# A change to a kernel

A Trainium2 kernel in Tile for eight cores. Each change is traced through the code before it is run; then its result is given, and at the end why.

## The inputs

From the reference program:

~~~python
kernel_name = 'mk_sandwich_d1_jaxref_r8_8caa69'
~~~

The reference program's inputs, by name, type and shape, before any split over the cores:

~~~text
L0_attn_x: bfloat16 [16, 256, 128]
L0_attn_fw_in_w: bfloat16 [512, 128]
L0_attn_fw_conv_w: bfloat16 [256, 1, 4]
L0_attn_fw_conv_b: bfloat16 [256]
L0_attn_fw_xproj_w: bfloat16 [40, 256]
L0_attn_fw_dt_w: bfloat16 [256, 8]
L0_attn_fw_dt_b: bfloat16 [256]
L0_attn_fw_Alog: bfloat16 [256, 16]
L0_attn_fw_Dp: bfloat16 [256]
L0_attn_fw_out_w: bfloat16 [128, 256]
L0_attn_bw_in_w: bfloat16 [512, 128]
L0_attn_bw_conv_w: bfloat16 [256, 1, 4]
L0_attn_bw_conv_b: bfloat16 [256]
L0_attn_bw_xproj_w: bfloat16 [40, 256]
L0_attn_bw_dt_w: bfloat16 [256, 8]
L0_attn_bw_dt_b: bfloat16 [256]
L0_attn_bw_Alog: bfloat16 [256, 16]
L0_attn_bw_Dp: bfloat16 [256]
L0_attn_bw_out_w: bfloat16 [128, 256]
L0_attn_proj_w: bfloat16 [128, 256]
L0_attn_proj_b: bfloat16 [128]
L0_attn_ln_w: bfloat16 [128]
L0_attn_ln_b: bfloat16 [128]
L0_ffn_w1_w: bfloat16 [512, 128]
L0_ffn_w1_s: bfloat16 [512]
L0_ffn_w2_w: bfloat16 [512, 128]
L0_ffn_w2_s: bfloat16 [512]
L0_ffn_h1_w: bfloat16 [512, 512]
L0_ffn_h1_s: bfloat16 [512]
L0_ffn_h2_w: bfloat16 [512, 512]
L0_ffn_h2_s: bfloat16 [512]
L0_ffn_w3_w: bfloat16 [128, 512]
L0_ffn_w3_s: bfloat16 [128]
~~~

## The kernel

This version passes the check below.

~~~python
import numpy as np
import concourse.bass as bass
from concourse import mybir
AF = mybir.ActivationFunctionType
ALU = mybir.AluOpType
BF = mybir.dt.bfloat16
F32 = mybir.dt.float32
EPS = 1e-5
def input_shard_spec():
    return {"L0_attn_x": (("core_a", "core_b", "hbm"), None, None)}
def kernel(tc, ins, outs):
    from contextlib import ExitStack
    with ExitStack() as es:
        es.enter_context(tc.manual_schedule(engines={mybir.EngineType.Activation, mybir.EngineType.DVE, mybir.EngineType.Pool, mybir.EngineType.PE}))
        body(tc, ins, outs, es)
def body(tc, ins, outs, es):
    nc = tc.nc
    out = outs[0]
    V, S, G, T = nc.vector, nc.scalar, nc.gpsimd, nc.tensor
    A = lambda k: ins["L0_attn_" + k]
    W = lambda k: ins["L0_ffn_" + k]
    DIRS = ("fw", "bw")
    cp = es.enter_context(tc.sbuf_pool(name="cst", bufs=1))
    wp = es.enter_context(tc.sbuf_pool(name="wrk", bufs=2))
    pp = es.enter_context(tc.psum_pool(name="ps", bufs=2))
    dp = es.enter_context(tc.tile_pool(name="dr", bufs=1, space=bass.MemoryType.DRAM))
    def ct(shape, dt, name):
        return cp.tile(shape, dt, name=name)
    x = ct([128, 2, 2, 128], BF, "x")
    ident = ct([128, 128], BF, "ident")
    inw, convw, cvec, alog, xpw, dtw, outw = {}, {}, {}, {}, {}, {}, {}
    for d in DIRS:
        inw[d] = ct([128, 4, 128], BF, "inw" + d)
        convw[d] = ct([128, 2, 4], BF, "convw" + d)
        cvec[d] = ct([128, 3, 2], BF, "cvec" + d)
        xpw[d] = ct([40, 256], BF, "xpw" + d)
        dtw[d] = ct([128, 2, 8], BF, "dtw" + d)
        alog[d] = ct([128, 2, 16], BF, "alog" + d)
        outw[d] = ct([128, 256], BF, "outw" + d)
    def ld(eng, dst, src):
        eng.dma_start(out=dst, in_=src)
    def load(d, what, eng=None):
        eng = eng or nc.sync
        if what == "convw":
            ld(eng, convw[d][:], A(d + "_conv_w")[:, :, :].rearrange("(h p) o k -> p h (o k)", p=128))
        elif what == "inw":
            ld(eng, inw[d][:, 0:2], A(d + "_in_w")[0:256, :].rearrange("(b p) i -> p b i", p=128))
        elif what == "inz":
            ld(eng, inw[d][:, 2:4], A(d + "_in_w")[256:512, :].rearrange("(b p) i -> p b i", p=128))
        elif what == "alog":
            ld(eng, alog[d][:], A(d + "_Alog")[:, :].rearrange("(h p) n -> p h n", p=128))
        elif what == "xpw":
            ld(eng, xpw[d][:], A(d + "_xproj_w")[:, :])
        elif what == "dtw":
            ld(eng, dtw[d][:], A(d + "_dt_w")[:, :].rearrange("(h p) r -> p h r", p=128))
        else:
            for j, nm in enumerate(("_conv_b", "_dt_b", "_Dp")):
                ld(eng, cvec[d][:, j, :], A(d + nm)[:].rearrange("(h p) -> p h", p=128))
    spm = tc.manual_schedule(engines={mybir.EngineType.SP})
    spm.__enter__()
    load("fw", "inw", nc.scalar)
    load("fw", "convw")
    ld(nc.sync, x[:, 0], A("x")[0, :, :].rearrange("(p t) d -> p t d", t=2))
    ld(nc.sync, x[:, 1], A("x")[1, :, :].rearrange("(t p) d -> p t d", t=2))
    load("fw", "alog")
    load("fw", "xpw")
    load("fw", "dtw")
    load("fw", "cvec")
    load("bw", "convw")
    load("bw", "inw")
    load("bw", "inz")
    load("fw", "inz")
    load("bw", "xpw")
    load("bw", "dtw")
    load("bw", "cvec")
    load("bw", "alog")
    one = ct([128, 1], F32, "one")
    junk = ct([128, 1], F32, "junk")
    wz = ct([128, 256], F32, "wz")
    mhalf = ct([128, 4], F32, "mhalf")
    ones1 = ct([1, 128], BF, "ones1")
    xT = ct([128, 2, 262], BF, "xT")
    Ebw = ct([128, 4, 128, 16], BF, "Ebw")
    Ed = dp.tile([4, 128, 2048], BF, name="Ed")
    Ed2 = dp.tile([4, 128, 1024], BF, name="Ed2")
    mask = ct([128, 128, 4], BF, "mask")
    NB = 8
    dAt = [ct([128, 2, 4, 256], F32, f"dA{i}") for i in range(4)]
    dA = [dAt[i // 2][:, i % 2] for i in range(NB)]
    V.memset(one[:], 1.0)
    V.memset(wz[:], 0.0)
    V.memset(mhalf[:], -0.5)
    V.memset(xT[:, :, 0:3], 0.0)
    V.memset(xT[:, :, 259:262], 0.0)
    V.memset(ones1[:], 1.0)
    V.memset(Ebw[:, 0], 0.0)
    wzb = wz[:].bitcast(BF)
    S.activation(junk[:], one[:], AF.Exp)
    G.memset(ident[:], 0.0)
    G.affine_select(out=ident[:], in_=ident[:], compare_op=ALU.not_equal, fill=1.0, base=0,
                    pattern=[[-1, 128]], channel_multiplier=1)
    G.tensor_copy(mask[:], ident[:].unsqueeze(2).broadcast_to([128, 128, 4]))
    for a in dA:
        G.memset(a[:, :, 0:1], 0.0)
    def warm(k, n=512, tag="y"):
        for _ in range(k):
            pj = pp.tile([128, 512], F32, name="pj", tag=tag)
            T.matmul(pj[:, :n], lhsT=wzb[:, :128], rhs=wzb[:, :n], start=True, stop=True)
    def rstd_of(mv, k, nm):
        ve = wp.tile([128, k], F32, name="ve", tag="ve")
        V.tensor_scalar_add(ve[:], mv[:, :, 1], EPS)
        rs = wp.tile([128, k], F32, name="rs", tag="rs" + nm)
        G.tensor_tensor(rs[:], ve[:], mhalf[:, :k], ALU.pow)
        return rs
    def stats(srcs, nm):
        k = len(srcs)
        mv = wp.tile([128, k, 2], F32, name="mv", tag="mv" + nm)
        for i, s_ in enumerate(srcs):
            st = wp.tile([128, 6], F32, name="st", tag="st", bufs=4)
            V.bn_stats(st[:], s_)
            V.bn_aggr(mv[:, i, :], st[:])
        return mv, rstd_of(mv, k, nm)
    def tok(s, t):
        return slice(t, 256, 2) if s == 0 else slice(t * 128, (t + 1) * 128)
    dtTs = {}
    cvf, negA, WK, WZ, xpT, WcT, dks = {}, {}, {}, {}, {}, {}, {}
    def prep_a(d):
        na = ct([128, 2, 16], F32, "na" + d)
        S.activation(na[:], alog[d][:], AF.Exp)
        negA[d] = ct([128, 2, 16], F32, "negA" + d)
        G.tensor_scalar(negA[d][:], na[:], -1.0, 0.0, ALU.mult, ALU.add)
    def prep_c(d):
        cvf[d] = ct([128, 3, 2], F32, "cvf" + d)
        G.tensor_copy(cvf[d][:], cvec[d][:])
    def prep_dk(d, h, eng):
        dk = wp.tile([128, 4, 128], BF, name="dk", tag="dk")
        eng.tensor_tensor(dk[:], ident[:].unsqueeze(1).broadcast_to([128, 4, 128]),
                          convw[d][:, h, :].unsqueeze(2).broadcast_to([128, 4, 128]), ALU.mult)
        dks[d, h] = dk
    def prep_w(d, h, evac, tag):
        if d not in WK:
            WK[d] = ct([128, 2, 4, 128], BF, "WK" + d)
        pw = pp.tile([128, 4, 128], F32, name="pw", tag=tag)
        T.matmul(pw[:], lhsT=inw[d][:, h, :], rhs=dks[d, h][:], start=True, stop=True)
        evac(WK[d][:, h], pw[:])
    def prep_x0(d, e1, e2, tag="m"):
        pz = pp.tile([128, 128 + 512], BF, name="pz", tag=tag)
        for h in range(2):
            T.transpose(pz[:8, 128 + h * 128:256 + h * 128], dtw[d][:, h, :], ident[:])
        for h in range(2):
            T.transpose(pz[:, h * 40:h * 40 + 40], xpw[d][:, h * 128:(h + 1) * 128], ident[:40, :40])
        dtT = ct([8, 256], BF, "dtT" + d)
        e1(dtT[:], pz[:8, 128:384])
        xpT[d] = ct([128, 2, 40], BF, "xpT" + d)
        e2(xpT[d][:], pz[:, 0:80].rearrange("p (h c) -> p h c", h=2))
        dtTs[d] = dtT
    def prep_x1(d, tag="m"):
        dtT = dtTs[d]
        pc = pp.tile([128, 2, 256], F32, name="pc", tag=tag)
        for h in range(2):
            T.matmul(pc[:, h, :], lhsT=xpw[d][0:8, h * 128:(h + 1) * 128], rhs=dtT[:], start=True, stop=True)
        WcT[d] = ct([128, 2, 256], BF, "WcT" + d)
        return pc
    def prep_z(d, evac, tag="m"):
        pz = pp.tile([128, 2, 128], BF, name="pzz", tag=tag)
        for h in range(2):
            T.transpose(pz[:, h, :], inw[d][:, 2 + h, :], ident[:])
        WZ[d] = ct([128, 2, 128], BF, "WZ" + d)
        evac(WZ[d][:], pz[:])
    u, zs, delta, Cb, duT = {}, {}, {}, {}, {}
    def conv(d, h, tag):
        pu = pp.tile([128, 2, 256], F32, name="pu", tag=tag)
        for k in range(4):
            o = k if d == "fw" else 6 - k
            T.matmul(pu[:], lhsT=WK[d][:, h, k, :], rhs=xT[:, :, o:o + 256], start=(k == 0), stop=(k == 3))
        return pu
    def usilu(d, h, pu):
        u[d, h] = ct([128, 2, 256], BF, f"u{d}{h}")
        S.activation(u[d, h][:], pu[:], AF.Silu, bias=cvf[d][:, 0, h:h + 1])
    def zproj(d, h, tag):
        pz = pp.tile([128, 2, 256], F32, name="pzp", tag=tag)
        T.matmul(pz[:], lhsT=WZ[d][:, h, :], rhs=xT[:, :, 3:259], start=True, stop=True)
        return pz
    def zsilu(d, h, pz):
        zs[d, h] = ct([128, 2, 256], BF, f"zs{d}{h}")
        S.activation(zs[d, h][:], pz[:], AF.Silu)
    def bproj(d, tag):
        pb = pp.tile([128, 4, 16], F32, name="pb", tag=tag)
        for i in range(4):
            s, t = divmod(i, 2)
            for h in range(2):
                T.matmul(pb[:, i, :], lhsT=u[d, h][:, s, t * 128:(t + 1) * 128], rhs=xpT[d][:, h, 8:24], start=(h == 0), stop=(h == 1))
        bt = ct([128, 4, 16], BF, "bt" + d)
        V.tensor_copy(bt[:], pb[:])
        return bt
    def cproj(d, evac):
        pc = pp.tile([128, 512], F32, name="pC", tag="m")
        for h in range(2):
            T.matmul(pc[:16, :], lhsT=xpT[d][:, h, 24:40], rhs=u[d, h][:], start=(h == 0), stop=(h == 1))
        cs = ct([16, 512], BF, "cs" + d)
        evac(cs[:], pc[:16, :])
        cd = dp.tile([16, 512], BF, name="cd" + d)
        nc.sync.dma_start(out=cd[:], in_=cs[:])
        Cb[d] = ct([128, 16, 512], BF, "Cb" + d)
        return cd
    def cload(d, cd, q):
        nc.sync.dma_start(out=Cb[d][:, q * 4:q * 4 + 4, :], in_=cd[q * 4:q * 4 + 4, :].unsqueeze(0).broadcast_to([128, 4, 512]))
    def ediag(bt):
        ed = Ed[:]
        nc.sync.dma_start(out=bass.AP(ed.tensor, ed.offset, [[2064, 128], [128 * 2048, 4], [1, 16]]), in_=bt[:])
    def dproj(d, h, tag):
        pd = pp.tile([128, 512], F32, name="pd", tag=tag)
        for h2 in range(2):
            T.matmul(pd[:], lhsT=WcT[d][:, h2, h * 128:(h + 1) * 128], rhs=u[d, h2][:], start=(h2 == 0), stop=(h2 == 1))
        return pd
    def dsoft(d, h, pd):
        delta[d, h] = ct([128, 2, 256], F32, f"delta{d}{h}")
        S.activation(delta[d, h][:].rearrange("p s l -> p (s l)"), pd[:], AF.Softplus, bias=cvf[d][:, 1, h:h + 1])
    def du_mul(d, h):
        du = wp.tile([128, 2, 256], BF, name="du", tag="du", bufs=2)
        V.tensor_mul(du[:], delta[d, h][:], u[d, h][:])
        return du
    def du_tr(d, h, du, evac, tag):
        pt = pp.tile([128, 4, 128], BF, name="pt", tag=tag)
        for i in range(4):
            s, t = divmod(i, 2)
            T.transpose(pt[:, i, :], du[:, s, t * 128:(t + 1) * 128], ident[:])
        duT[d, h] = ct([128, 4, 128], BF, f"duT{d}{h}")
        evac(duT[d, h][:], pt[:])
    DpD = {}
    def prep_dp(d):
        DpD[d] = ct([128, 2, 128], BF, "DpD" + d)
        for h in range(2):
            G.tensor_scalar(DpD[d][:, h, :], ident[:], cvf[d][:, 2, h:h + 1], 0.0, ALU.mult, ALU.add)
    def table(f):
        S.activation(junk[:], one[:], f)
    VC, SC = V.tensor_copy, S.copy
    warm(7)
    def ln1_n(s):
        mv, rs = ms[s]
        xns[s] = []
        for t in range(2):
            xn = wp.tile([128, 128], BF, name="xn", tag="xn", bufs=4)
            V.tensor_scalar(xn[:], x[:, s, t, :], mv[:, t, 0:1], rs[:, t:t + 1], ALU.subtract, ALU.mult)
            xns[s].append(xn)
    def ln1_t(s):
        pT = pp.tile([128, 2, 128], BF, name="pT", tag="m")
        for t in range(2):
            T.transpose(pT[:, t, :], xns[s][t][:], ident[:])
        xns[s] = pT
    def ln1_e(s):
        pT = xns[s]
        if s == 0:
            VC(xT[:, s, 3:259].rearrange("i (p t) -> i t p", t=2), pT[:])
        else:
            VC(xT[:, s, 3:259], pT[:].rearrange("i t p -> i (t p)"))
    def conv_s(d, s, h):
        for k in range(4):
            o = k if d == "fw" else 6 - k
            T.matmul(pus[h][:, s, :], lhsT=WK[d][:, h, k, :], rhs=xT[:, s, o:o + 256], start=(k == 0), stop=(k == 3),
                     skip_group_check=True)
    prep_dk("fw", 0, V)
    prep_dk("fw", 1, G)
    ms = [stats([x[:, s, t, :] for t in range(2)], "l1") for s in range(2)]
    prep_w("fw", 0, SC, "dbu")
    prep_w("fw", 1, SC, "dbu")
    prep_a("fw")
    table(AF.Silu)
    prep_c("fw")
    prep_x0("fw", VC, VC)
    pcw = prep_x1("fw")
    SC(WcT["fw"][:], pcw[:])
    xns = {}
    ln1_n(0)
    ln1_t(0)
    ln1_n(1)
    ln1_t(1)
    ln1_e(0)
    ln1_e(1)
    pus = [pp.tile([128, 2, 256], F32, name="pu", tag="dbu") for h in range(2)]
    for h in range(2):
        for sq in range(2):
            conv_s("fw", sq, h)
    for h in range(2):
        usilu("fw", h, pus[h])
    prep_dk("bw", 0, G)
    prep_dk("bw", 1, G)
    prep_c("bw")
    prep_dp("fw")
    prep_w("bw", 0, VC, "y")
    prep_w("bw", 1, VC, "y")
    table(AF.Softplus)
    pd = [dproj("fw", 0, "m")]
    bt = bproj("fw", "y")
    pd.append(dproj("fw", 1, "dbu"))
    for h in range(2):
        dsoft("fw", h, pd[h])
    Efw = wp.tile([128, 4096], BF, name="Efw", tag="ea", bufs=1)[:].rearrange("p (q i l n) -> p q i l n", q=2, i=4, n=4)
    Efw2 = wp.tile([128, 4096], BF, name="Efw2", tag="eb", bufs=1)[:].rearrange("p (i l n) -> p i l n", i=4, n=8)
    def efw(eng, q, a=0, b=4):
        eng.tensor_tensor(Efw[:, q, :, :, a:b], mask[:, :, a:b].unsqueeze(1).broadcast_to([128, 4, 128, b - a]),
                          bt[:, :, q * 4 + a:q * 4 + b].unsqueeze(2).broadcast_to([128, 4, 128, b - a]), ALU.mult)
    for i in range(4):
        nc.sync.dma_start(out=Ed2[i], in_=Ebw[:, 0, :64, :].rearrange("p l n -> p (l n)"))
    cdf = cproj("fw", VC)
    cload("fw", cdf, 0)
    ed2 = Ed2[:]
    nc.sync.dma_start(out=bass.AP(ed2.tensor, ed2.offset, [[1032, 128], [128 * 1024, 4], [1, 8]]), in_=bt[:, :, 8:16])
    cload("fw", cdf, 1)
    nc.sync.dma_start(out=Efw2.rearrange("p i l n -> p i (l n)"), in_=Ed2[:].rearrange("i p c -> p i c"))
    cload("fw", cdf, 2)
    cload("fw", cdf, 3)
    for i in range(4):
        nc.sync.dma_start(out=Ed[i], in_=Ebw[:, 0].rearrange("p l n -> p (l n)"))
    table(AF.Exp)
    efw(G, 1)
    ex = {}
    ex["u0"] = conv("bw", 0, "m")
    du0 = du_mul("fw", 0)
    efw(V, 0)
    du_tr("fw", 0, du0, VC, "y")
    prep_dp("bw")
    for d in DIRS:
        ld(nc.sync, outw[d][:], A(d + "_out_w")[:, :])
    projw = ct([128, 256], BF, "projw")
    ld(nc.sync, projw[:], A("proj_w")[:, :])
    projb = ct([1, 128], BF, "projb")
    ld(nc.sync, projb[:], A("proj_b")[:].unsqueeze(0))
    lnwb = ct([128, 2, 128], BF, "lnwb")
    ld(nc.sync, lnwb[:, 0, :], A("ln_w")[:].unsqueeze(0).broadcast_to([128, 128]))
    ld(nc.sync, lnwb[:, 1, :], A("ln_b")[:].unsqueeze(0).broadcast_to([128, 128]))
    w12 = ct([128, 2, 4, 128], BF, "w12")
    h12 = wp.tile([128, 2, 4, 512], BF, name="h12", tag="big", bufs=1)
    w3 = ct([128, 512], BF, "w3")
    sv = ct([128, 4, 4], BF, "sv")
    s3 = ct([128, 1], BF, "s3")
    for j, nm in enumerate(("w1", "w2")):
        ld(nc.sync, w12[:, j], W(nm + "_w")[:, :].rearrange("(b p) i -> p b i", p=128))
    for j, nm in enumerate(("h1", "h2")):
        ld(nc.sync, h12[:, j], W(nm + "_w")[:, :].rearrange("(b p) i -> p b i", p=128))
    ld(nc.sync, w3[:], W("w3_w")[:, :])
    for j, nm in enumerate(("w1", "w2", "h1", "h2")):
        ld(nc.sync, sv[:, j, :], W(nm + "_s")[:].rearrange("(b p) -> p b", p=128))
    ld(nc.sync, s3[:], W("w3_s")[:].unsqueeze(1))
    spm.__exit__(None, None, None)
    prT = ct([128, 2, 128], BF, "prT")
    prS = ct([128, 128], BF, "prS")
    Wo = {}
    svf = ct([128, 4, 4], F32, "svf")
    w12T = ct([128, 2, 4, 128], BF, "w12T")
    h12T = ct([128, 2, 4, 512], BF, "h12T")
    w3T = ct([128, 4, 128], BF, "w3T")
    def wt(p4, dst, nm):
        p = pp.tile([128, 4, 128], BF, name="p" + nm, tag="m")
        for b, src in enumerate(p4):
            T.transpose(p[:, b, :], src, ident[:])
        S.copy(dst, p[:, :len(p4), :])
    def prep_pr():
        wt([projw[:, i * 128:(i + 1) * 128] for i in range(2)], prT[:], "pr")
        G.tensor_add(prS[:], prT[:, 0, :], prT[:, 1, :])
    def prep_o(i):
        d = DIRS[i]
        pw = pp.tile([128, 2, 128], F32, name="pwo", tag="m")
        for h in range(2):
            T.matmul(pw[:, h, :], lhsT=outw[d][:, h * 128:(h + 1) * 128], rhs=prT[:, i, :], start=True, stop=True)
        Wo[d] = ct([128, 2, 128], BF, "Wo" + d)
        S.copy(Wo[d][:], pw[:])
    def prep_s():
        G.tensor_copy(svf[:], sv[:])
        G.tensor_scalar(svf[:, 0, :], svf[:, 0, :], 0.5, 0.0, ALU.mult, ALU.add)
        G.tensor_tensor(svf[:, 1, :], svf[:, 1, :], svf[:, 0, :], ALU.mult)
        s3f = ct([128, 1], F32, "s3f")
        G.tensor_copy(s3f[:], s3[:])
        G.tensor_scalar(w3[:], w3[:], s3f[:], 0.0, ALU.mult, ALU.add)
        for b in range(4):
            G.tensor_scalar(w12[:, 1, b, :], w12[:, 1, b, :], svf[:, 1, b:b + 1], 0.0, ALU.mult, ALU.add)
    def ffn_w(i):
        if i < 2:
            wt([w12[:, i, b, :] for b in range(4)], w12T[:, i], "w12")
        elif i < 10:
            j, kb = divmod(i - 2, 4)
            wt([h12[:, j, b, kb * 128:(kb + 1) * 128] for b in range(4)], h12T[:, j, kb, :].rearrange("p (b o) -> p b o", b=4), "h12")
        else:
            wt([w3[:, b * 128:(b + 1) * 128] for b in range(4)], w3T[:], "w3")
    yps, yg, pbs, hhs, gs = {}, {}, {}, {}, {}
    chunks = [("fw", 0, h, c) for h in range(2) for c in range(8)] + \
             [("bw", 0, h, c) for h in range(2) for c in range(4)] + \
             [("hf", t, h, c) for t in (1, 0) for h in range(2) for c in range(2)]
    LAST = len(chunks) - 1
    def exps(i):
        d, s, h, c = chunks[i]
        a = dA[i % NB]
        if d == "fw":
            av = a.rearrange("p (s n) l -> p s n l", s=2)
            for n in range(2):
                S.activation(av[:, :, n, 1:256], delta[d, h][:, :, 1:256], AF.Exp, scale=negA[d][:, h, c * 2 + n:c * 2 + n + 1])
        else:
            if chunks[i - NB][0] == "fw":
                G.memset(a[:, :, 255:256], 0.0)
            for n in range(4):
                S.activation(a[:, n, 0:255], delta[d, h][:, s, 0:255], AF.Exp, scale=negA[d][:, h, c * 4 + n:c * 4 + n + 1])
    def pair_view(k):
        return dAt[k][:].rearrange("p u n l -> p u (n l)").rearrange("p u (n l) -> p u n l", l=128)
    def exps_pair(k):
        h, c = divmod(k, 2)
        av = pair_view(k)
        for n in range(8):
            S.activation(av[:, :, n, :], delta["bw", h][:, 1, :].rearrange("p (u l) -> p u l", u=2), AF.Exp,
                         scale=negA["bw"][:, h, c * 8 + n:c * 8 + n + 1])
        G.memset(av[:, 1, :, 127:128], 0.0)
    carry = {}
    def carry_in(k):
        av = pair_view(k)
        cy = wp.tile([128, 8], BF, name="cy", tag="cy", bufs=2)
        G.tensor_tensor(cy[:], av[:, 0, :, 127], hhs[24 + k][:].rearrange("p (n l) -> p n l", l=128)[:, :, 0], ALU.mult)
        G.memset(av[:, 0, :, 127:128], 0.0)
        carry[k] = cy
    def da_of(i):
        if i < 24:
            return dA[i % NB].rearrange("p n l -> p (n l)")
        return dAt[(i - 24) % 4][:, 1 if i < 28 else 0].rearrange("p n l -> p (n l)")
    def dbu(i, fill=True):
        d, s, h, c = chunks[i]
        if d == "fw":
            pb = pp.tile([128, 2, 2, 256], F32, name="pbu", tag="dbu")
            n0 = c * 2
            for s in range(2):
                for t in range(2):
                    e = Efw[:, n0 // 4, s * 2 + t, :, n0 % 4:n0 % 4 + 2] if n0 < 8 else Efw2[:, s * 2 + t, :, n0 - 8:n0 - 6]
                    T.matmul(pb[:, s, :, t * 128:(t + 1) * 128], lhsT=duT[d, h][:, s * 2 + t, :],
                             rhs=e.rearrange("p l n -> p n l"), start=(t == 0), stop=(t == 1), skip_group_check=True)
            pbs[i] = pb[:].rearrange("p s n l -> p (s n l)")
        elif d == "hf":
            pb = pp.tile([128, 8, 128], F32, name="pbu", tag="dbu")
            for n2 in range(2):
                n = c * 8 + n2 * 4
                T.matmul(pb[:, n2 * 4:n2 * 4 + 4, :], lhsT=duT["bw", h][:, 2 + s, :],
                         rhs=Ebw[:, 2 + s, :, n:n + 4].rearrange("p l n -> p n l"), start=True, stop=(s == 1), skip_group_check=True)
                if s == 0:
                    T.matmul(pb[:, n2 * 4:n2 * 4 + 4, 127], lhsT=ident[:], rhs=carry[i - 28][:, n2 * 4:n2 * 4 + 4],
                             start=False, stop=True, skip_group_check=True)
            pbs[i] = pb[:].rearrange("p n l -> p (n l)")
        else:
            pb = pp.tile([128, 4, 256], F32, name="pbu", tag="dbu")
            for n2 in range(2):
                n = c * 4 + n2 * 2
                for t in range(2):
                    T.matmul(pb[:, n2 * 2:n2 * 2 + 2, t * 128:(t + 1) * 128], lhsT=duT[d, h][:, s * 2 + t, :],
                             rhs=Ebw[:, s * 2 + t, :, n:n + 2].rearrange("p l n -> p n l"), start=(t == 0), stop=(t == 1),
                             skip_group_check=True)
            pbs[i] = pb[:].rearrange("p n l -> p (n l)")
    def scan(i, a=0, b=1024):
        d = chunks[i][0]
        if i not in hhs:
            hhs[i] = wp.tile([128, 1024], BF, name="hh", tag="hh", bufs=4)
        hh = hhs[i][:, a:b]
        av, bv = da_of(i)[:, a:b], pbs[i][:, a:b]
        if d == "fw":
            V.tensor_tensor_scan(hh, av, bv, 0.0, ALU.mult, ALU.add)
        else:
            V.tensor_tensor_scan(hh[:, ::-1], av[:, ::-1], bv[:, ::-1], 0.0, ALU.mult, ALU.add)
    def cmul(i, eng=None, n0=0, n1=8):
        eng = eng or G
        d, s, h, c = chunks[i]
        if i not in gs:
            gs[i] = wp.tile([128, 1024], BF, name="g", tag="g", bufs=4)
        g = gs[i][:]
        if d == "fw":
            eng.tensor_tensor(g.rearrange("p (s n l) -> p s n l", s=2, n=2), hhs[i][:].rearrange("p (s n l) -> p s n l", s=2, n=2),
                              Cb[d][:, c * 2:c * 2 + 2, :].rearrange("p n (s l) -> p s n l", s=2), ALU.mult)
        elif d == "bw":
            eng.tensor_tensor(g.rearrange("p (n l) -> p n l", n=4), hhs[i][:].rearrange("p (n l) -> p n l", n=4),
                              Cb[d][:, c * 4:c * 4 + 4, 0:256], ALU.mult)
        else:
            eng.tensor_tensor(g.rearrange("p (n l) -> p n l", n=8)[:, n0:n1, :], hhs[i][:].rearrange("p (n l) -> p n l", n=8)[:, n0:n1, :],
                              Cb["bw"][:, c * 8 + n0:c * 8 + n1, 256 + s * 128:384 + s * 128], ALU.mult)
    def yacc(i, n0=0, n1=8):
        d, s, h, c = chunks[i]
        key = (d, s, h)
        if c == 0 and n0 == 0:
            yp = yps[key] = pp.tile([128, 512], F32, name="yp", tag="y")
            if d == "fw":
                T.matmul(yp[:], lhsT=DpD[d][:, h, :], rhs=u[d, h][:], start=True, stop=False)
            elif d == "bw":
                T.matmul(yp[:, :256], lhsT=DpD[d][:, h, :], rhs=u[d, h][:, s, :], start=True, stop=False)
            else:
                T.matmul(yp[:, :128], lhsT=DpD["bw"][:, h, :], rhs=u["bw", h][:, 1, s * 128:(s + 1) * 128], start=True, stop=False)
        yp = yps[key]
        g = gs[i][:]
        if d == "fw":
            gv = g.rearrange("p (s n l) -> p s n l", s=2, n=2)
            for n in range(2):
                T.matmul(yp[:], lhsT=ident[:], rhs=gv[:, :, n, :], start=False, stop=(c == 7 and n == 1))
        elif d == "bw":
            for n in range(4):
                T.matmul(yp[:, :256], lhsT=ident[:], rhs=g[:, n * 256:(n + 1) * 256], start=False, stop=(c == 3 and n == 3))
        else:
            for n in range(n0, n1):
                T.matmul(yp[:, :128], lhsT=ident[:], rhs=g[:, n * 128:(n + 1) * 128], start=False, stop=(c == 1 and n == 7))
    def ygate(i):
        d, s, h, c = chunks[i]
        if d == "fw" and c == 7:
            yg[d, h] = ct([128, 2, 256], BF, f"yg{d}{h}")
            V.tensor_mul(yg[d, h][:], yps[d, s, h][:].rearrange("p (s l) -> p s l", s=2), zs[d, h][:])
        elif d == "bw" and c == 3:
            yg[d, s, h] = ct([128, 256], BF, f"yg{d}{s}{h}")
            V.tensor_mul(yg[d, s, h][:], yps[d, s, h][:, :256], zs[d, h][:, s, :])
        elif d == "hf" and c == 1:
            if s == 1:
                yg["bw", 1, h] = ct([128, 256], BF, f"ygb1{h}")
            V.tensor_mul(yg["bw", 1, h][:, s * 128:(s + 1) * 128], yps[d, s, h][:, :128], zs["bw", h][:, 1, s * 128:(s + 1) * 128])
    class Post:
        def __init__(self, s, ts, nm, tag):
            self.s, self.ts, self.nm, self.tag = s, ts, nm, tag
            self.k = len(ts)
            self.N = 128 * self.k
        def ps(self, shape, dt, name, tag=None):
            return pp.tile(shape, dt, name=name, tag=tag or self.tag)
        def sb(self, shape, dt, name):
            return wp.tile(shape, dt, name=name, tag=name + self.nm, bufs=1)
        def stats(self, f, nm):
            self.mv, self.rs = stats([f(i) for i in range(self.k)], nm + self.nm)
        def po_a(self, tag=None):
            s = self.s
            self.po = po = self.ps([128, self.k, 128], F32, "po", tag)
            for i, t in enumerate(self.ts):
                T.matmul(po[:, i, :], lhsT=ones1[:], rhs=projb[:], start=(i == 0), stop=False, skip_group_check=True)
                T.matmul(po[:, i, :], lhsT=xT[:, s, 3:259][:, tok(s, t)], rhs=prS[:], start=False, stop=False, skip_group_check=True)
                for h in range(2):
                    T.matmul(po[:, i, :], lhsT=yg["fw", h][:, s, tok(s, t)], rhs=Wo["fw"][:, h, :], start=False, stop=False, skip_group_check=True)
                T.matmul(po[:, i, :], lhsT=yg["bw", s, 0][:, tok(s, t)], rhs=Wo["bw"][:, 0, :], start=False, stop=False, skip_group_check=True)
        def po_b(self):
            s, po = self.s, self.po
            for i, t in enumerate(self.ts):
                T.matmul(po[:, i, :], lhsT=yg["bw", s, 1][:, tok(s, t)], rhs=Wo["bw"][:, 1, :], start=False, stop=(i == self.k - 1), skip_group_check=True)
        def ln_a(self):
            po = self.po
            self.stats(lambda i: po[:, i, :], "p1")
            self.t0 = self.sb([128, self.k, 128], F32, "t0")
            for i in range(self.k):
                V.scalar_tensor_tensor(self.t0[:, i, :], po[:, i, :], self.mv[:, i, 0:1], lnwb[:, 0, :], ALU.subtract, ALU.mult)
        def ln_b(self):
            t1 = self.t1 = self.sb([128, self.k, 128], F32, "t1")
            for i in range(self.k):
                V.scalar_tensor_tensor(t1[:, i, :], self.t0[:, i, :], self.rs[:, i:i + 1], lnwb[:, 1, :], ALU.mult, ALU.add)
            self.stats(lambda i: t1[:, i, :], "p2")
            for i in range(self.k):
                V.tensor_scalar(t1[:, i, :], t1[:, i, :], self.mv[:, i, 0:1], 0.0, ALU.subtract, ALU.add)
        def ln_c(self):
            x2 = self.x2 = self.sb([128, self.k, 128], F32, "x2")
            for i, t in enumerate(self.ts):
                V.scalar_tensor_tensor(x2[:, i, :], self.t1[:, i, :], self.rs[:, i:i + 1], x[:, self.s, t, :], ALU.mult, ALU.add)
            self.stats(lambda i: x2[:, i, :], "p3")
        def ln_d(self, evac):
            pT = self.ps([128, self.N], BF, "pT2")
            for i in range(self.k):
                xn = wp.tile([128, 128], BF, name="xn2", tag="xn", bufs=4)
                V.tensor_scalar(xn[:], self.x2[:, i, :], self.mv[:, i, 0:1], self.rs[:, i:i + 1], ALU.subtract, ALU.mult)
                T.transpose(pT[:, i * 128:(i + 1) * 128], xn[:], ident[:])
            self.xT2 = self.sb([128, self.N], BF, "xn2T")
            evac(self.xT2[:], pT[:])
            if self.s == 0:
                hb = wp.tile([128, 4096], BF, name="hba", tag="ea", bufs=1)[:, :3072]
            else:
                if "hb" not in yg:
                    yg["hb"] = wp.tile([128, 4096], BF, name="hbb", tag="eb", bufs=1)
                hb = yg["hb"][:, self.ts[0] * 2048:self.ts[0] * 2048 + 1536]
            self.hT, self.g0, self.g1 = [hb[:, a * 4 * self.N:(a + 1) * 4 * self.N].rearrange("p (j n) -> p j n", j=4) for a in range(3)]
            self.gl = {}
        def glu_mm(self, j):
            pa = self.ps([128, 2, self.N], F32, "pa")
            for i in range(2):
                T.matmul(pa[:, i, :], lhsT=w12T[:, i, j, :], rhs=self.xT2[:], start=True, stop=True)
            th = wp.tile([128, self.N], F32, name="th", tag="th" + self.nm, bufs=2)
            S.activation(th[:], pa[:, 0, :], AF.Tanh, scale=svf[:, 0, j:j + 1])
            self.gl[j] = pa, th
        def glu_v(self, j):
            pa, th = self.gl[j]
            sa = wp.tile([128, self.N], F32, name="sa", tag="sa" + self.nm, bufs=2)
            V.scalar_tensor_tensor(sa[:], th[:], 1.0, pa[:, 0, :], ALU.add, ALU.mult)
            V.tensor_mul(self.hT[:, j, :], pa[:, 1, :], sa[:])
        def hid(self, l, js):
            cur, nx = (self.hT, self.g0) if l == 0 else (self.g0, self.g1)
            for j in js:
                pg = self.ps([128, self.N], F32, "pg")
                for k in range(4):
                    T.matmul(pg[:], lhsT=h12T[:, l, k, j * 128:(j + 1) * 128], rhs=cur[:, k, :], start=(k == 0), stop=(k == 3))
                S.activation(nx[:, j, :], pg[:], AF.Gelu, scale=svf[:, 2 + l, j:j + 1])
        def fin_a(self):
            self.po = po = self.ps([128, self.k, 128], F32, "po3")
            for i in range(self.k):
                for k in range(4):
                    T.matmul(po[:, i, :], lhsT=self.g1[:, k, i * 128:(i + 1) * 128], rhs=w3T[:, k, :], start=(k == 0), stop=(k == 3))
            self.stats(lambda i: po[:, i, :], "p4")
            self.y = self.sb([128, self.k, 128], F32, "t0")
            for i in range(self.k):
                V.tensor_scalar(self.y[:, i, :], po[:, i, :], self.mv[:, i, 0:1], 0.0, ALU.subtract, ALU.add)
        def fin_b(self):
            self.ob = self.sb([128, self.N], BF, "ob")
            for i in range(self.k):
                V.scalar_tensor_tensor(self.ob[:, i * 128:(i + 1) * 128], self.y[:, i, :], self.rs[:, i:i + 1], self.x2[:, i, :], ALU.mult, ALU.add)
        def gather(self):
            s = self.s
            if "ev" not in yg:
                yg["ev"] = wp.tile([128, 4 * 8 * 128], BF, name="ev", tag="big", bufs=1)
            o = 0 if s == 0 else 2048 + self.ts[0] * 1024
            ev = yg["ev"][:, o:o + 8 * self.N].rearrange("p (r f) -> p r f", r=8)
            with tc.collective(replica_groups=[list(range(8))], shared_outs=[ev], sems=1) as cc:
                (recv,) = cc.sems
                inc = cc.remote_dma_broadcast_einops(ev, self.ob[:], remote_sem=recv, repeat="R p f -> S p R f")
                cc.wait_inc(recv, inc, acquire=[ev])
            if s == 0:
                nc.sync.dma_start(out=out[:, :, :].rearrange("(r s) (p t) d -> s p r (t d)", s=2, t=2)[0], in_=ev)
            else:
                nc.sync.dma_start(out=out[:, :, :].rearrange("(r s) (t p) d -> s t p r d", s=2, t=2)[1, self.ts[0]], in_=ev)
    P0, PU, PL = Post(0, (0, 1), "a", "m"), Post(1, (1,), "b", "m"), Post(1, (0,), "c", "dbu")
    def slot(i):
        if i == 0:
            ex["du"] = du_mul("fw", 1)
            du_tr("fw", 1, ex["du"], SC, "y")
            pcw = prep_x1("bw", "y")
            SC(WcT["bw"][:], pcw[:])
            prep_a("bw")
        elif i == 4:
            ex["z0"] = zproj("fw", 0, "y")
            table(AF.Silu)
            usilu("bw", 0, ex["u0"])
            usilu("bw", 1, ex["u1"])
            zsilu("fw", 0, ex["z0"])
        elif i == 5:
            zsilu("fw", 1, zproj("fw", 1, "m"))
            zsilu("bw", 0, zproj("bw", 0, "m"))
            zsilu("bw", 1, zproj("bw", 1, "y"))
            table(AF.Softplus)
        elif i == 7:
            for h in range(2):
                dsoft("bw", h, dproj("bw", h, "m"))
            table(AF.Exp)
        elif i == 8:
            btb = bproj("bw", "m")
            ediag(btb)
            nc.sync.dma_start(out=Ebw[:].rearrange("p i l n -> p i (l n)"), in_=Ed[:].rearrange("i p c -> p i c"))
        elif i == 9:
            cdb = cproj("bw", SC)
            for q in range(4):
                cload("bw", cdb, q)
        elif i in (10, 11):
            du_tr("bw", i - 10, du_mul("bw", i - 10), SC, "m")
            if i == 11:
                prep_s()
        elif i == 12:
            prep_pr()
        elif i in (13, 14):
            prep_o(i - 13)
        elif 15 <= i <= 24:
            ffn_w(i - 15)
        if i == 25:
            ffn_w(10)
            P0.po_a()
            P0.po_b()
            P0.ln_a()
        elif i == 26:
            P0.ln_b()
        elif i == 27:
            P0.ln_c()
            table(AF.Gelu)
        elif i == 28:
            P0.ln_d(SC)
            P0.glu_mm(0)
            P0.glu_mm(1)
        elif i == 29:
            P0.glu_v(0)
            P0.glu_v(1)
            P0.glu_mm(2)
            P0.glu_mm(3)
        elif i == 30:
            P0.glu_v(2)
            P0.glu_v(3)
            PU.po_a()
            PU.po_b()
            PU.ln_a()
            P0.hid(0, [0, 1])
        elif i == 31:
            PU.ln_b()
            P0.hid(0, [2, 3])
    ne = ny = 0
    upto = {0: 5, 1: 7, 2: 9, 3: 10, 4: 10, 5: 10, 6: 10, 7: 10}
    ne = 0
    for _ in range(3):
        exps(ne)
        ne += 1
    dbu(0)
    ex["u1"] = conv("bw", 1, "m")
    prep_z("fw", SC, "y")
    prep_z("bw", SC, "y")
    prep_x0("bw", SC, SC, "y")
    for i in range(LAST + 1):
        if i < LAST:
            dbu(i + 1)
        if i < LAST:
            scan(i)
        else:
            scan(i, 512, 1024)
            scan(i, 0, 512)
        while ne < min(upto.get(i, i + 5), 24):
            exps(ne)
            ne += 1
        if i in (17, 19, 21, 23):
            exps_pair((i - 17) // 2)
        if 25 <= i <= 28:
            carry_in(i - 25)
        if i < LAST:
            cmul(i)
        lag = 3 if i < 23 else 2
        while ny <= i - lag:
            yacc(ny)
            ygate(ny)
            ny += 1
        slot(i)
    cmul(LAST, G, 4, 8)
    cmul(LAST, V, 0, 4)
    PL.po_a("y")
    yacc(LAST - 1)
    yacc(LAST, 0, 8)
    PU.ln_c()
    ygate(LAST)
    PL.po_b()
    PL.ln_a()
    PU.ln_d(SC)
    PL.ln_b()
    for j in range(4):
        PU.glu_mm(j)
        PU.glu_v(j)
    PL.ln_c()
    P0.hid(1, [0, 1, 2, 3])
    PL.ln_d(VC)
    for j in range(4):
        PL.glu_mm(j)
        PL.glu_v(j)
    PU.hid(0, [0, 1, 2, 3])
    P0.fin_a()
    PL.hid(0, [0, 1, 2, 3])
    P0.fin_b()
    P0.gather()
    PU.hid(1, [0, 1, 2, 3])
    PL.hid(1, [0, 1, 2, 3])
    PU.fin_a()
    PU.fin_b()
    PU.gather()
    PL.fin_a()
    PL.fin_b()
    PL.gather()
~~~

## The check

Each version is built for the chip and then run in the instruction-level simulator with its race detector on. The run must end, and the outputs must be finite and agree with the reference within bounds. A version can fail by a data race, a semaphore race, a deadlock, NaN or inf, wrong values, a read of memory that it has not written, or a refusal by the build. The simulator fills memory that was never written with NaN and refuses most reads of bytes that still belong to an earlier tile. Tile gives a tile its slot at its first write; tiles of one tag take their slots in the order in which the code first writes them, while other ready work may be reordered; a deadlock over slots is found when the kernel is built.

## Change 1, to the kernel above

~~~diff
--- before.py
+++ after.py
@@ -395,8 +395,6 @@
             for n in range(2):
                 S.activation(av[:, :, n, 1:256], delta[d, h][:, :, 1:256], AF.Exp, scale=negA[d][:, h, c * 2 + n:c * 2 + n + 1])
         else:
-            if chunks[i - NB][0] == "fw":
-                G.memset(a[:, :, 255:256], 0.0)
             for n in range(4):
                 S.activation(a[:, n, 0:255], delta[d, h][:, s, 0:255], AF.Exp, scale=negA[d][:, h, c * 4 + n:c * 4 + n + 1])
     def pair_view(k):
@@ -407,7 +405,13 @@
         for n in range(8):
             S.activation(av[:, :, n, :], delta["bw", h][:, 1, :].rearrange("p (u l) -> p u l", u=2), AF.Exp,
                          scale=negA["bw"][:, h, c * 8 + n:c * 8 + n + 1])
-        G.memset(av[:, 1, :, 127:128], 0.0)
+    def resets(i):
+        if i >= 28 or chunks[i][0] == "fw":
+            return
+        if chunks[i][0] == "bw":
+            G.memset(dA[i % NB][:, :, 255:256], 0.0)
+        else:
+            G.memset(pair_view(i - 24)[:, 1, :, 127:128], 0.0)
     carry = {}
     def carry_in(k):
         av = pair_view(k)
@@ -496,7 +500,7 @@
                 T.matmul(yp[:, :256], lhsT=ident[:], rhs=g[:, n * 256:(n + 1) * 256], start=False, stop=(c == 3 and n == 3))
         else:
             for n in range(n0, n1):
-                T.matmul(yp[:, :128], lhsT=ident[:], rhs=g[:, n * 128:(n + 1) * 128], start=False, stop=(c == 1 and n == 7))
+                T.matmul(yp[:, :128], lhsT=ident[:], rhs=g[:, n * 128:(n + 1) * 128], start=False, stop=(c == 1 and n == (3 if n1 == 4 else 7) and not (n0 == 4)))
     def ygate(i):
         d, s, h, c = chunks[i]
         if d == "fw" and c == 7:
@@ -568,10 +572,15 @@
             self.hT, self.g0, self.g1 = [hb[:, a * 4 * self.N:(a + 1) * 4 * self.N].rearrange("p (j n) -> p j n", j=4) for a in range(3)]
             self.gl = {}
         def glu_mm(self, j):
-            pa = self.ps([128, 2, self.N], F32, "pa")
+            if self.N == 128:
+                if j == 0:
+                    self.pa4 = self.ps([128, 4, 2, 128], F32, "pa4", "dbu")
+                pa = self.pa4[:, j]
+            else:
+                pa = self.ps([128, 2, self.N], F32, "pa")
             for i in range(2):
                 T.matmul(pa[:, i, :], lhsT=w12T[:, i, j, :], rhs=self.xT2[:], start=True, stop=True)
-            th = wp.tile([128, self.N], F32, name="th", tag="th" + self.nm, bufs=2)
+            th = wp.tile([128, self.N], F32, name="th", tag="th" + self.nm, bufs=2 if self.k == 2 else 4)
             S.activation(th[:], pa[:, 0, :], AF.Tanh, scale=svf[:, 0, j:j + 1])
             self.gl[j] = pa, th
         def glu_v(self, j):
@@ -613,7 +622,7 @@
                 nc.sync.dma_start(out=out[:, :, :].rearrange("(r s) (p t) d -> s p r (t d)", s=2, t=2)[0], in_=ev)
             else:
                 nc.sync.dma_start(out=out[:, :, :].rearrange("(r s) (t p) d -> s t p r d", s=2, t=2)[1, self.ts[0]], in_=ev)
-    P0, PU, PL = Post(0, (0, 1), "a", "m"), Post(1, (1,), "b", "m"), Post(1, (0,), "c", "dbu")
+    P0, PU, PL = Post(0, (0, 1), "a", "m"), Post(1, (1,), "b", "m"), Post(1, (0,), "c", "y")
     def slot(i):
         if i == 0:
             ex["du"] = du_mul("fw", 1)
@@ -652,10 +661,10 @@
             prep_pr()
         elif i in (13, 14):
             prep_o(i - 13)
-        elif 15 <= i <= 24:
-            ffn_w(i - 15)
+        if 23 <= i <= 27:
+            for k in range((i - 23) * 2, min((i - 22) * 2, 11) if i < 27 else 11):
+                ffn_w(k)
         if i == 25:
-            ffn_w(10)
             P0.po_a()
             P0.po_b()
             P0.ln_a()
@@ -671,19 +680,18 @@
         elif i == 29:
             P0.glu_v(0)
             P0.glu_v(1)
+            PU.po_a()
+            PU.po_b()
+            PU.ln_a()
             P0.glu_mm(2)
             P0.glu_mm(3)
         elif i == 30:
             P0.glu_v(2)
             P0.glu_v(3)
-            PU.po_a()
-            PU.po_b()
-            PU.ln_a()
-            P0.hid(0, [0, 1])
+            PU.ln_b()
+            P0.hid(0, [0, 1, 2, 3])
         elif i == 31:
-            PU.ln_b()
-            P0.hid(0, [2, 3])
-    ne = ny = 0
+            PU.ln_c()
     upto = {0: 5, 1: 7, 2: 9, 3: 10, 4: 10, 5: 10, 6: 10, 7: 10}
     ne = 0
     for _ in range(3):
@@ -694,14 +702,22 @@
     prep_z("fw", SC, "y")
     prep_z("bw", SC, "y")
     prep_x0("bw", SC, SC, "y")
+    ny = 0
     for i in range(LAST + 1):
         if i < LAST:
             dbu(i + 1)
+        todo = []
+        while ny <= i - (3 if i < 22 else 2):
+            yacc(ny)
+            todo.append(ny)
+            ny += 1
         if i < LAST:
             scan(i)
         else:
             scan(i, 512, 1024)
+            cmul(i, G, 4, 8)
             scan(i, 0, 512)
+            cmul(i, V, 0, 4)
         while ne < min(upto.get(i, i + 5), 24):
             exps(ne)
             ne += 1
@@ -711,42 +727,45 @@
             carry_in(i - 25)
         if i < LAST:
             cmul(i)
-        lag = 3 if i < 23 else 2
-        while ny <= i - lag:
-            yacc(ny)
-            ygate(ny)
-            ny += 1
+        if i >= 14 and i + 2 < 28:
+            resets(i + 2)
+        for k in todo:
+            ygate(k)
         slot(i)
-    cmul(LAST, G, 4, 8)
-    cmul(LAST, V, 0, 4)
-    PL.po_a("y")
+    PL.po_a("m")
     yacc(LAST - 1)
-    yacc(LAST, 0, 8)
-    PU.ln_c()
+    yacc(LAST, 4, 8)
+    yacc(LAST, 0, 4)
     ygate(LAST)
     PL.po_b()
     PL.ln_a()
+    P0.hid(1, [0, 1])
     PU.ln_d(SC)
     PL.ln_b()
     for j in range(4):
         PU.glu_mm(j)
-        PU.glu_v(j)
+    PU.glu_v(0)
+    PU.glu_v(1)
+    P0.hid(1, [2, 3])
     PL.ln_c()
-    P0.hid(1, [0, 1, 2, 3])
+    PU.glu_v(2)
+    PU.glu_v(3)
     PL.ln_d(VC)
+    PU.hid(0, [0, 1])
     for j in range(4):
         PL.glu_mm(j)
+    P0.fin_a()
+    for j in range(4):
         PL.glu_v(j)
-    PU.hid(0, [0, 1, 2, 3])
-    P0.fin_a()
-    PL.hid(0, [0, 1, 2, 3])
     P0.fin_b()
     P0.gather()
+    PU.hid(0, [2, 3])
+    PL.hid(0, [0, 1, 2, 3])
     PU.hid(1, [0, 1, 2, 3])
-    PL.hid(1, [0, 1, 2, 3])
     PU.fin_a()
     PU.fin_b()
     PU.gather()
+    PL.hid(1, [0, 1, 2, 3])
     PL.fin_a()
     PL.fin_b()
     PL.gather()
~~~

### Trace

1. The diff in order:
 - `exps` and `exps_pair` lose their G memsets. A new `resets(i)` writes the same columns of `dA`.
 - `yacc` gets a new `stop` expression.
 - `glu_mm` uses one `pa4` [128,4,2,128] F32 in tag "dbu" for N == 128. `th` gets 4 buffers there.
 - `PL` moves from tag "dbu" to "y".
 - `ffn_w` moves to slots 23..27. `PU` work moves to slots 29..31.
 - The loop runs `yacc` before `scan` and `ygate` after it. The last `cmul`s move into the loop.
 - The tail is reordered, and `PL.po_a` goes to "m".

2. Is every reset column zero before its scan? At trip i, `resets(i + 2)` covers 16 at i=14 through 27 at i=25.
 - Chunk 16: `exps(16)` is issued at i=12 (`i + 5` = 17) and writes 0:255. The memset of column 255 of `dA[0]` comes at i=14, and scan 16 at i=16. The earlier reader, scan 8, precedes both.
 - Chunk 23: exps at i=19, reset of `dA[7]` at i=21, scan at i=23.
 - Pairs: `exps_pair(0..3)` run at i=17, 19, 21, 23 and the resets of 24..27 at i=22, 23, 24, 25, so each follows its pair, and scans 24..27 come later still.
 - `exps_pair(0)` overwrites `dA[0]` and `dA[1]` only after scan 17 in the same trip.
 - Chunks 28..31 use half u=0, whose column 127 `carry_in` zeroes at i=25..28. The guard `i >= 28` is therefore consistent, and no scan reads a stale decay.

3. Does `yacc` run before its `g` exists? At i=3, `yacc(0)` follows `cmul(0)`. At i=22 the lag becomes 2, so 19 and 20 run, and `cmul(20)` was issued at i=20. At i=31, `yacc(29)` runs. Tag "g" has 4 buffers: `cmul(i)` needs `yacc(i-4)`, issued by trip i-1. PE waits for earlier G work, and G for earlier scans and for the `yacc` calls just named.

4. Can tag "y" (2 slots) jam now that `yacc` precedes `ygate`? At i=22, `yacc(20)` takes a new `yp` before `ygate(19)`. The live ones are (bw,0,0) and the new one; (fw,0,1) was gated by `ygate(15)` at i=18. `yacc(24)` at i=26 needs `ygate(19)` from i=22; `yacc(26)` at i=28 needs `ygate(23)` from i=25; `yacc(28)` at i=30 needs `ygate(25)` from i=27; `yacc(30)` needs `ygate(27)` from i=29. Each releaser is earlier in code on V.

5. The stop flag: ordinary hf calls have n1=8, n0=0, so n=7 stops when c=1. For chunk 31, `yacc(LAST, 4, 8)` gives no stop because n0 is 4, and `yacc(LAST, 0, 4)` stops at n=3. The only start is in chunk 30. All eight terms are added once.

6. The split last chunk: `scan(i, 512, 1024)`, then G multiplies n 4..7, then `scan(i, 0, 512)`, then V multiplies 0..3. Column 127 of each 128-column run is zero, so starting each half at 0.0 is right. G and V touch disjoint halves of hh and g. The `if i < LAST` guard prevents a second multiply.

7. Are Post inputs written in time? `PU.po_b` at slot 29 reads `yg["bw",1,1]` at 128:256, made by `ygate(27)` in trip 29 before `slot`. `P0.po_b` at slot 25 follows `ygate(23)` in trip 25. `PL.po_a` reads `yg["bw",1,0]` at 0:128 from `ygate(29)`, trip 31. `PL.po_b` follows `ygate(LAST)`.

8. `ffn_w`: i=23 gives 0,1; 24 gives 2,3; 25 gives 4,5; 26 gives 6,7; 27 gives 8,9,10. All eleven exist before `glu_mm` at 28. `prep_s` ran at 11.

9. Tag "m": slot 29 puts PU.po after `glu_v(0)` and `glu_v(1)`. `pa` of j=3 then waits for PU.po, freed by V in `ln_a`, which precedes `glu_v(2)`. In the tail, `P0.hid(1, [0, 1])` has its second `pg` wait for PL.po, freed by `PL.ln_a` just before. No wait points to later code. `P0.hid(1, [2, 3])` precedes `P0.fin_a`, and `PU.hid(0, [2, 3])` precedes `PU.hid(1)`.

10. `pa4`: 4*2*128*4 = 4096 bytes, two banks, the size of the hf `pbu` already in "dbu". The tags stay 4+2+2 = 8 banks. Each j takes 1024 bytes, so j=0,1 share a bank. Could `start=True` at j=1 destroy j=0? The Trainium skill's PSUM page says that the flag clears written-bits, not data, and each matmul here is a complete group. Could PE writing j=1 collide with ACT reading j=0? Tile orders two engines on one bank within a tensor, and the code order (matmul, tanh, matmul) makes no cycle. PL's `pa4` takes the other slot, freed by a finished scan. Each V op has one PSUM tensor input: `pa` beside `sa` or `th`.

11. `th`: four tanh results are live before `glu_v(0)`, and four buffers hold them. For PL, `P0.fin_a` sits between, harmlessly. Growth is 2*2*512 = 2048 bytes.

12. SBUF sum, padded to 32 bytes. cst: through `mask` 25536; `dAt` 32768; prep tables 9088; u and zs 8192; bt and cs 2304; Cb 32768; delta, duT, DpD 13312; FFN and projection 17568; yg 4096; total 145632. wrk: statistics 1856; dk, du, xn 5120; ea, eb, big 24576; hh and g 16384; cy 64; Post tiles 8192; th 6144; sa 4096; total 66432. The sum is 212064 against about 208 KiB (224-16 KiB) on the skill's SBUF page. It fits with about 800 bytes left, a thin margin.

13. hb regions: PU 2048..3583, PL 0..1535, disjoint in one "eb" tile. Gathers stay in the order P0, PU, PL, each after its `fin_b`.

14. Nothing found fails. The riskiest new access is the shared-bank `pa4`, closed by Tile's bank ordering and the single-matmul groups; next is the tight SBUF total. The forecast is a pass.

Verdict before the run: it passes the check (chance of passing: 85 in 100).

### Result

The version passed the check.

## Why change 1 passed

A near version deadlocked:

~~~text
concourse.bass_interp.DeadlockException: Deadlock detected!
Tile po_1209 (needed by I-1210, InstMatmult from kernel.py::531) is waiting for a slot of tag 'm' of pool 'ps' (bufs=2); all of that tag's slots are held by pa_1199, pa_1204.
If the tiles on a line above must be live at the same time, raise bufs= for their tag or give some of them another tag.
Core 0, ins I-1211, InstMatmult from kernel.py::532 deadlocked waiting for instruction I-1210, InstMatmult from kernel.py::531 to start in instruction I-1211
Core 0, ins I-1212, InstMatmult from kernel.py::534 deadlocked waiting for instruction I-1211, InstMatmult from kernel.py::532 to start in instruction I-1212
[cut]
~~~

From that version to this one:

~~~diff
--- before.py
+++ after.py
@@ -581,5 +581,5 @@
             for i in range(2):
                 T.matmul(pa[:, i, :], lhsT=w12T[:, i, j, :], rhs=self.xT2[:], start=True, stop=True)
-            th = wp.tile([128, self.N], F32, name="th", tag="th" + self.nm, bufs=2)
+            th = wp.tile([128, self.N], F32, name="th", tag="th" + self.nm, bufs=2 if self.k == 2 else 4)
             S.activation(th[:], pa[:, 0, :], AF.Tanh, scale=svf[:, 0, j:j + 1])
             self.gl[j] = pa, th
@@ -681,9 +681,9 @@
             P0.glu_v(0)
             P0.glu_v(1)
-            P0.glu_mm(2)
-            P0.glu_mm(3)
             PU.po_a()
             PU.po_b()
             PU.ln_a()
+            P0.glu_mm(2)
+            P0.glu_mm(3)
         elif i == 30:
             P0.glu_v(2)
~~~

The easiest place to break was tag "m" of pool "ps", which has two slots, around slots 28 to 30.

At i == 28, `P0.glu_mm(0)` and `P0.glu_mm(1)` fill both slots with `pa`. `P0.glu_v(0)` and `P0.glu_v(1)` at i == 29 are the last readers and free them. In this version `PU.po_a()`, `PU.po_b()`, `PU.ln_a()` come next. `po` takes one slot, and `P0.glu_mm(2)` takes the other. `P0.glu_mm(3)` waits for `po`, whose last readers are in `PU.ln_a()`, already written earlier on the Vector queue. Every wait points backward in code.

The near version wrote `P0.glu_mm(2)` and `P0.glu_mm(3)` before `PU.po_a()`. Both slots then held `pa` tiles, freed only by `P0.glu_v(2)` and `P0.glu_v(3)` at i == 30, behind `PU.ln_a()`. `PU.ln_a()` reads `po`, and `po` waits for a slot: a cycle. The message names its slot wait: `po_1209` waits for tag 'm', held by `pa_1199` and `pa_1204`, likely those of j = 2 and 3.

The same edit raises `th` to four buffers for the one-tile Posts. Four `PU.glu_mm` calls precede `PU.glu_v(0)`; two `th` buffers would make the third tanh wait for `PU.glu_v(0)`, which needs only the work of j = 0 and 1, so that alone closes no cycle. For `PL` two would likely close one (not run): `P0.fin_a()` stands between, its Vector reads ahead of `PL.glu_v(0)` and its matmuls behind those of j = 3, which share a bank with the waiting tanh of j = 2.

The trace in hindsight. The forecast was right. Step 9 decided it: it found that `pa` of j=3 waits for `PU.po`, freed by `ln_a`, "which precedes `glu_v(2)`". The near version had that order too; it lacked `PU.po_a()` ahead of `P0.glu_mm(2)`, on which the step's wait rests. Step 11 covers the `th` buffers.

Step 4 holds: chunk 20 is (bw,0,1) with c=0, so `yacc(20)` does take a new `yp` at i=22; the key live beside it, (bw,0,0), is gated by `ygate(19)` in that same trip, and `yacc(24)` needs that, as the step says, so no jam follows. No step of the trace is found false.

The pass settles the doubt over the SBUF total of step 12, which the build accepted, and over `pa4` sharing banks in the simulator; the chip itself was not run.

To carry over. When PSUM work of one tag is moved among pipelined stages, list the tag's holders at each new tile and check that the last reader of the one it replaces is written earlier on its in-order engine than anything that needs the new tile.
